# A change to a kernel

A Trainium2 kernel in Tile for eight cores. Each change is traced through the code before it is run; then its result is given, and at the end why.

## The inputs

From the reference program:

~~~python
kernel_name = 'mk_adj_resnorm_d4_adj_r2_50ebd6'
~~~

The reference program's inputs, by name, type and shape, before any split over the cores:

~~~text
x: bfloat16 [2048, 256]
adj: bfloat16 [2048, 2048]
L0_gnn_t: bfloat16 [1]
L0_gnn_weight: bfloat16 [256, 256]
L2_gnn_Wq: bfloat16 [256, 2048]
L2_gnn_Wk: bfloat16 [256, 2048]
L2_gnn_Wv: bfloat16 [256, 2048]
L2_gnn_Wout: bfloat16 [2048, 256]
L3_gnn_weight: bfloat16 [256, 256]
L3_gnn_bias: bfloat16 [256]
~~~

## The kernel

This version passes the check below. Parts that the changes do not touch are left out, as marked.

~~~python
import numpy as np
import ml_dtypes
import concourse.bass as bass
import concourse.tile as tile
from concourse import mybir
BF = mybir.dt.bfloat16
F32 = mybir.dt.float32
ALU = mybir.AluOpType
ACTF = mybir.ActivationFunctionType
GROUPS = [list(range(8))]
EPS = 1e-5
ORD = [(rh, 2 * c2 + cc_) for c2 in range(4) for rh in range(2) for cc_ in range(2)]
ESHIFT = 40.0
INV_LO, INV_HI = 1e-30, 2e-9
def input_shard_spec():
    return {"L2_gnn_Wout": (("core_a", "core_b", "hbm"), None)}
def kernel(tc, ins, outs):
    nc = tc.nc
    out = outs[0]
    ident_np = np.eye(128, dtype=np.float32).astype(ml_dtypes.bfloat16)
    sel_np = np.zeros((128, 2, 4, 128), np.float32)
    for p in range(128):
# ... lines 23 to 28 left out
    def dep(later, earlier):
        tc.add_manual_dep(later.ins, earlier.ins.name,
                          mybir.DependencyInfo(mybir.DependencyClass.Sync, mybir.DependencyReason.DATA),
                          reason="dma order")
    with tc.sbuf_pool(name="sb", bufs=1) as sb, tc.sbuf_pool(name="wk", bufs=3) as wk, \
            tc.psum_pool(name="ps", bufs=1) as ps:
        def T(shape, name, dt=BF, tag=None):
            return sb.tile(shape, dt, name=name, tag=tag or name)
        def bank(tag, dt=F32, bufs=1):
            return ps.tile([128, 512] if dt == F32 else [128, 1024], dt, name=f"bank_{tag}", tag=tag, bufs=bufs)
        pid = nc.sync.partition_id()
        ident = T([128, 128], "ident")
        adjR = [T([128, 2048], f"adjR{t}", tag="r3" + "ab"[t]) for t in range(2)]
        xs = T([128, 2, 8, 256], "xs", tag="r0")
        xo = T([128, 2, 256], "xo")
        W0 = T([128, 2, 256], "W0")
        W3 = T([128, 2, 256], "W3")
        tt = T([128, 1], "tt")
        Wq = T([128, 2, 2048], "Wq")
        Wk = T([128, 2, 2048], "Wk")
        Wv = T([128, 2, 2048], "Wv", tag="r4")
        Wo = T([128, 2, 256], "Wo")
        sel = T([128, 2, 4, 128], "sel")
        biasb = T([128, 256], "biasb")
        adj = ins["adj"]
        x = ins["x"]
        xv = x[:, :].rearrange("(p h c) d -> p h c d", h=2, c=8)
        nc.scalar.dma_start(out=ident[:], in_=ident_d[:, :])
        nc.scalar.dma_start(out=xs[:, 0, 0:4], in_=xv[:, 0, 0:4])
        nc.scalar.dma_start(out=xs[:, 0, 4:6], in_=xv[:, 0, 4:6])
        aown = adj[bass.ds(pid * 256, 256), :].rearrange("(p t) m -> t p m", t=2)
        xown = x[bass.ds(pid * 256, 256), :].rearrange("(p t) m -> p t m", t=2)
        for nt in range(2):
            nc.sync.dma_start(out=adjR[nt][:], in_=aown[nt])
        nc.sync.dma_start(out=xs[:, 0, 6:8], in_=xv[:, 0, 6:8])
        nc.sync.dma_start(out=xs[:, 1], in_=xv[:, 1])
        nc.sync.dma_start(out=tt[:], in_=ins["L0_gnn_t"][None, :].to_broadcast([128, 1]))
        nc.sync.dma_start(out=xo[:], in_=xown)
        nc.sync.dma_start(out=W0[:], in_=ins["L0_gnn_weight"][:, :].rearrange("(k p) e -> p k e", p=128))
        nc.sync.dma_start(out=Wo[:], in_=ins["L2_gnn_Wout"][:, :].rearrange("(k p) e -> p k e", p=128))
        nc.sync.dma_start(out=Wv[:], in_=ins["L2_gnn_Wv"][:, :].rearrange("(k p) e -> p k e", p=128))
        wkv = ins["L2_gnn_Wk"][:, :].rearrange("(k p) e -> p k e", p=128)
        nc.sync.dma_start(out=Wk[:, :, 0:512], in_=wkv[:, :, 0:512])
        wqv = ins["L2_gnn_Wq"][:, :].rearrange("(k p) (v t e) -> t p k v e", p=128, v=4, t=2)
        Wqv = Wq[:].rearrange("p k (v t e) -> p t k v e", v=4, t=2)
        def load_wq(t):
            return [nc.sync.dma_start(out=Wqv[:, t, k], in_=wqv[t][:, k]) for k in range(2)]
        load_wq(0)
        nc.sync.dma_start(out=W3[:], in_=ins["L3_gnn_weight"][:, :].rearrange("(k p) e -> p k e", p=128))
        late1 = [nc.sync.dma_start(out=Wk[:, :, 512:2048], in_=wkv[:, :, 512:2048])] + load_wq(1)
        x1s = T([128, 2, 258], "x1s")
        x1g = [T([128, 8, 258], f"x1g{t}", tag=f"rx{t}") for t in range(2)]
        ETo = T([128, 4, 16, 64], "ETo", tag="r5")
        ETg = [T([128, 8, 16, 64], f"ETg{q}") for q in range(4)]
        recvP = T([128, 8, 256], "recvP")
        recvA = T([128, 4, 256], "recvA")
        recvB = T([128, 4, 256], "recvB")
        x3s = T([128, 2, 256], "x3s")
        x3g = [T([128, w, 256], f"x3g{t}") for t, w in enumerate((8, 4, 4))]
        hs = T([128, 2, 256], "hs")
        cen = T([128, 2, 256], "cen")
        W3c = T([128, 2, 256], "W3c")
# ... lines 91 to 96 left out
        for _ in range(11):
            nc.tensor.matmul(pw[:], lhsT=wz[:, 0:128], rhs=wz[:], start=True, stop=True)
        mhalf = T([128, 2], "mhalf", F32)
        phalf = T([128, 2], "phalf", F32)
# ... lines 101 to 103 left out
        ones2 = T([128, 128], "ones2")
        nc.gpsimd.memset(mhalf[:], -0.5)
        nc.gpsimd.memset(phalf[:], 0.5)
        nc.gpsimd.memset(esh[:], ESHIFT)
        nc.gpsimd.memset(ones[:], 1.0)
        nc.gpsimd.memset(onesf[:], 1.0)
        nc.gpsimd.memset(ones2[:], 1.0)
        nc.gpsimd.memset(x1s[:, :, 256:257], 1.0)
        nc.gpsimd.memset(x1s[:, :, 257:258], 0.0)
        nc.gpsimd.memset(epsb[:], EPS)
        nc.gpsimd.memset(cen[:], -1.0 / 256.0)
        for k in range(2):
            blk = cen[:, k, k * 128:k * 128 + 128]
            nc.gpsimd.tensor_tensor(blk, blk, ident[:], ALU.add)
        ttf = T([128, 1], "ttf", F32)
        omt = T([128, 1], "omt", F32)
        def vec_copy(o, i):
            nc.vector.tensor_copy(o, i)
        def act_copy(o, i):
            nc.scalar.copy(o, i)
        def stats_a(v, lo=0, hi=128):
            st = wk.tile([128, 6], F32, name="ln_st")
            mv = wk.tile([128, 2], F32, name="ln_mv")
            rstd = wk.tile([128, 1], F32, name="ln_rstd")
            nc.vector.bn_stats(st[lo:hi], v)
            nc.vector.bn_aggr(mv[lo:hi], st[lo:hi])
            nc.vector.tensor_scalar(rstd[lo:hi], mv[lo:hi, 1:2], EPS, None, ALU.add)
            def fin():
                nc.gpsimd.tensor_tensor(rstd[lo:hi], rstd[lo:hi], mhalf[lo:hi, 0:1], ALU.pow)
                return mv[lo:hi, 0:1], rstd[lo:hi]
            return fin
        def stats_s(v, lo=0, hi=128, eps=None):
            st = wk.tile([128, 6], F32, name="ln_st")
            mv = wk.tile([128, 2], F32, name="ln_mv")
            rstd = wk.tile([128, 1], F32, name="ln_rstd")
            nc.vector.bn_stats(st[lo:hi], v)
            nc.vector.bn_aggr(mv[lo:hi], st[lo:hi])
            nc.scalar.activation(rstd[lo:hi], mv[lo:hi, 1:2], ACTF.Sqrt, bias=epsb[lo:hi] if eps is None else eps)
            def fin():
                nc.vector.reciprocal(rstd[lo:hi], rstd[lo:hi])
                return mv[lo:hi, 0:1], rstd[lo:hi]
            return fin
        def norm(o, v, m, r):
            return nc.vector.tensor_scalar(o, v, m, r, ALU.subtract, ALU.mult)
        shared = [g[:] for g in x1g] + [e[:] for e in ETg] + [recvP[:], recvA[:], recvB[:]] + [g[:] for g in x3g] + [g[:] for g in yg]
        with tc.collective(replica_groups=GROUPS, shared_outs=shared, sems=17) as cc:
            sem = list(cc.sems)
            def gather(dst, src, pat, **kw):
                s = sem.pop(0)
                r = cc.remote_dma_broadcast_einops(dst, src, remote_sem=s, repeat=pat, **kw)
                cc.wait_inc(s, 16, acquire=[dst])
                return cc.last_trigger
            def exchange(dst, src):
                s = sem.pop(0)
                cc.remote_dma_broadcast_einops(dst, src, remote_sem=s, rearrange="R (S i) j d -> S (R i) j d")
                cc.wait_inc(s, 16, acquire=[dst])
            def exchange_rows(dst, srcs):
                s = sem.pop(0)
                for q, src in enumerate(srcs):
                    cc.remote_dma_broadcast_einops(dst[64 * q:64 * q + 64], src, remote_sem=s, rearrange="R (S i) j d -> S (i j) R d")
                cc.wait_inc(s, 16 * len(srcs), acquire=[dst])
            ET = mybir.EngineType
            with tc.manual_schedule(engines={ET.PE, ET.DVE, ET.Activation, ET.Pool}):
                adjT = T([128, 16, 256], "adjT", tag="rA")
                adjTv = adjT[:].rearrange("p (a r b) n -> p r a b n", a=4, r=2)
                adjTi = adjT[:].rearrange("p (g e k t) n -> p t e g k n", g=2, e=2, k=2)
                cnt = T([128, 2], "cnt", F32)
                rcnt = T([128, 2], "rcnt", F32)
                inc = T([128, 2, 2048], "inc", tag="r2")
                sd = T([128, 2, 128], "sd", tag="x3T")
                sB = T([128, 256], "sB", tag="ys")
                xoT = T([128, 2, 256], "xoT", F32)
                zT = T([128, 2, 256], "zT")
                pz = [bank(f"O{i}") for i in range(4)]
                def adj_tr(nt, rh, ev):
                    pt = bank("A", BF, 3)
                    for c in range(8):
                        nc.tensor.transpose(pt[:, c * 128:c * 128 + 128], adjR[nt][:, 8 * rh + c::16], ident[:])
                    return lambda: ev(adjTv[:, rh, :, :, nt * 128:nt * 128 + 128], pt[:].rearrange("p (a b n) -> p a b n", a=4, b=2))
                def count(nt):
                    nc.vector.tensor_scalar(inc[:, nt, :], adjR[nt][:, :], 0.0, 0.0, ALU.is_gt, ALU.add,
                                            accum_out=cnt[:, nt:nt + 1])
                    nc.vector.tensor_scalar(rcnt[:, nt:nt + 1], cnt[:, nt:nt + 1], 1e-24, None, ALU.max)
                    nc.gpsimd.tensor_tensor(rcnt[:, nt:nt + 1], rcnt[:, nt:nt + 1], mhalf[:, 0:1], ALU.pow)
                def scale_b(pb):
                    for nt in range(2):
                        nc.vector.tensor_scalar(sd[:, nt, :], ident[:], rcnt[:, nt:nt + 1], None, ALU.mult)
                    nc.tensor.matmul(pb, lhsT=ones2[:], rhs=sd[:].rearrange("p t n -> p (t n)"), start=True, stop=True)
                    nc.vector.tensor_copy(sB[:], pb)
                def inc_mask(t):
                    nc.vector.tensor_scalar(incT[t][:].rearrange("p (g e k) n -> p (g e k) n", g=2, e=2),
                                            adjT[:, t::2, :], 0.0, None, ALU.is_gt)
                def inc_half(t, e):
                    return incT[t][:].rearrange("p (g e k) n -> p e g k n", g=2, e=2)[:, e]
                def inc_mul(eng, t, e):
                    for g in range(2):
                        o = inc_half(t, e)[:, g]
                        eng.tensor_tensor(o, o, sB[:, None, :].to_broadcast([128, 2, 256]), ALU.mult)
                def inc_add(eng, t, e):
                    o = inc_half(t, e)
                    for g in range(2):
                        eng.tensor_tensor(o[:, g], o[:, g], adjTi[:, t, e, g], ALU.add)
                def l0(nt, rh, c0=0, c1=8):
                    for c in range(c0, c1):
                        for dt in range(2):
                            nc.tensor.matmul(pz[2 * nt + dt][:, 0:128], lhsT=xs[:, rh, c, dt * 128:dt * 128 + 128],
                                             rhs=adjT[:, ORD.index((rh, c)), nt * 128:nt * 128 + 128],
                                             start=(rh == 0 and c == 0), stop=(rh == 1 and c == 7))
                def z_out(nt):
                    sl = slice(nt * 128, nt * 128 + 128)
                    for dt in range(2):
                        nc.vector.scalar_tensor_tensor(zT[:, dt, sl], pz[2 * nt + dt][:, 0:128], ttf[:], xoT[:, dt, sl], ALU.mult, ALU.add)
                def y_mm(nt):
                    py = bank("M") if nt == 0 else bank("O0")
                    nc.tensor.matmul(py[:, 0:256], lhsT=ident[:], rhs=xo[:, nt, :], start=True, stop=False)
                    for dt in range(2):
                        nc.tensor.matmul(py[:, 0:256], lhsT=zT[:, dt, nt * 128:nt * 128 + 128], rhs=W0[:, dt, :], start=False, stop=(dt == 1))
                    return py
                def exp_adj(q):
                    nc.scalar.activation(ETo[:, q], adjT[:, :, 64 * q:64 * q + 64], ACTF.Exp, scale=2.0, bias=esh[:])
                def mask_adj(q):
                    eq = wk.tile([128, 16, 64], BF, name="eq", bufs=1)
                    nc.vector.tensor_scalar(eq[:], adjT[:, :, 64 * q:64 * q + 64], 0.0, None, ALU.not_equal)
                    nc.vector.tensor_tensor(ETo[:, q], ETo[:, q], eq[:], ALU.mult)
                gat = []
                def send_e(q):
                    for lo, hi in ([(0, 4), (4, 16)] if q == 0 else [(0, 16)]):
                        gat.append(gather(ETg[q][:, :, lo:hi, :], ETo[:, q, lo:hi, :], "R p k i -> S p R k i"))
                WvT = None
                def wvt(c2, ev):
                    pt = bank("A", BF, 3) if c2 < 3 else bank("M", BF)
                    for cc_ in range(2):
                        c = 2 * c2 + cc_
                        for dpt in range(2):
                            for dt in range(2):
                                o = cc_ * 512 + dpt * 256 + dt * 128
                                nc.tensor.transpose(pt[:, o:o + 128],
                                                    Wv[:, dt, c * 256 + dpt * 128:c * 256 + dpt * 128 + 128], ident[:])
                    ev(WvT[:, 2 * c2:2 * c2 + 2], pt[:].rearrange("p (c a b) -> p c a b", c=2, a=2))
                def wvo_at(dt, c2):
                    if c2 < 2:
                        return Wvo[:, dt, c2]
                    return Wv[:, dt, 512 * c2:512 * c2 + 512].rearrange("p (c e) -> p c e", c=2)
                def wvo(c2, dt, pw, ev):
                    for cc_ in range(2):
                        c = 2 * c2 + cc_
                        for dpt in range(2):
                            nc.tensor.matmul(pw[:, cc_ * 256:cc_ * 256 + 256], lhsT=WvT[:, c, dpt, dt * 128:dt * 128 + 128],
                                             rhs=Wo[:, dpt, :], start=(dpt == 0), stop=(dpt == 1))
                    ev(wvo_at(dt, c2), pw[:].rearrange("p (c e) -> p c e", c=2))
                def send_x1(t):
                    for e in range(2):
                        gather(x1g[t][:, 4 * e:4 * e + 4, :], x1s[e::2, t, :], "R (i k) d -> S (R i) k d", sizes={"k": 4})
                e0 = adj_tr(0, 0, act_copy)
                e1 = adj_tr(0, 1, vec_copy)
                e0()
                count(0)
                e1()
                l0(0, 0, 0, 4)
                e2 = adj_tr(1, 0, act_copy)
                e2()
                e3 = adj_tr(1, 1, act_copy)
                e3()
                count(1)
                l0(0, 0, 4, 8)
                l0(1, 0)
                incT = [T([128, 8, 256], f"incT{h}", tag="r3" + "ab"[h]) for h in range(2)]
                inc_mask(0)
                pt = bank("M", BF)
                for dt in range(2):
                    for nt in range(2):
                        nc.tensor.transpose(pt[:, dt * 256 + nt * 128: dt * 256 + nt * 128 + 128],
                                            xo[:, nt, dt * 128:dt * 128 + 128], ident[:])
                pb = bank("A", F32, 3)
                scale_b(pb[:, 0:256])
                nc.vector.tensor_copy(ttf[:], tt[:])
                nc.vector.tensor_scalar(omt[:], ttf[:], -1.0, 1.0, ALU.mult, ALU.add)
                nc.scalar.activation(xoT[:], pt[:, 0:512].rearrange("p (a b) -> p a b", a=2), ACTF.Copy, scale=omt[:])
                inc_mul(nc.vector, 0, 0)
                inc_add(nc.gpsimd, 0, 0)
                l0(0, 1)
                z_out(0)
                exp_adj(0)
                exp_adj(1)
                l0(1, 1, 0, 5)
                y0 = y_mm(0)
                l0(1, 1, 5, 8)
                inc_mul(nc.vector, 0, 1)
                fin0 = stats_a(y0[:, 0:256])
                z_out(1)
                m0, r0 = fin0()
                ln0 = norm(x1s[:, 0, 0:256], y0[:, 0:256], m0, r0)
                send_x1(0)
                WvT = T([128, 8, 2, 256], "WvT", tag="r0")
                wvt(0, act_copy)
                y1 = y_mm(1)
                inc_add(nc.vector, 0, 1)
                fin1 = stats_a(y1[:, 0:256])
                wvt(1, act_copy)
                inc_mask(1)
                m1, r1 = fin1()
                ln1 = norm(x1s[:, 1, 0:256], y1[:, 0:256], m1, r1)
                send_x1(1)
                for d in late1:
                    dep(d, ln1)
                wvt(2, act_copy)
                wvt(3, act_copy)
                for e in range(2):
                    inc_mul(nc.vector, 1, e)
                    inc_add(nc.vector, 1, e)
                Wvo = T([128, 2, 2, 2, 256], "Wvo")
                for dt in range(2):
                    wvo(0, dt, bank(("O3", "O0")[dt]), act_copy)
                exp_adj(2)
                exp_adj(3)
                mask_adj(0)
                send_e(0)
                x2o = T([128, 2, 256], "x2o")
                x2T = T([128, 2, 256], "x2T")
                rdeg = T([128, 2], "rdeg", F32)
                p1 = [bank(f"O{1 + nt}") for nt in range(2)]
                for t in range(2):
                    for e in range(2):
                        for nt in range(2):
                            for k in range(4):
                                nc.tensor.matmul(p1[nt][:, 0:257], lhsT=inc_half(t, e)[:, k % 2, k // 2, nt * 128:nt * 128 + 128],
                                                 rhs=x1g[t][:, 4 * e + k, 0:257], start=(t + e + k == 0), stop=(t + e + k == 5))
                nb = 0
                for c2 in range(1, 3):
                    for dt in range(2):
                        wvo(c2, dt, bank(("O3", "M", "O0")[nb % 3]), act_copy)
                        nb += 1
                lns = []
                for nt in range(2):
                    v = wk.tile([128, 256], F32, name="v")
                    lns.append((v, p1[nt], *[wk.tile([128, w], F32, name=nm) for w, nm in ((6, "ln_st"), (2, "ln_mv"), (1, "ln_rstd"))]))
                def l1_ops(nt):
                    v, p, st, mv, rstd = lns[nt]
                    nc.vector.reciprocal(rdeg[:, nt:nt + 1], p[:, 256:257])
                    yield
                    nc.vector.scalar_tensor_tensor(v[:], p[:, 0:256], rdeg[:, nt:nt + 1], x1s[:, nt, 0:256], ALU.mult, ALU.add)
                    yield
                    nc.vector.bn_stats(st[:], v[:])
                    yield
                    nc.vector.bn_aggr(mv[:], st[:])
                    yield
                    nc.vector.tensor_scalar(rstd[:], mv[:, 1:2], EPS, None, ALU.add)
                    nc.gpsimd.tensor_tensor(rstd[:], rstd[:], mhalf[:, 0:1], ALU.pow)
                    yield
                    norm(x2o[:, nt, :], v[:], mv[:, 0:1], rstd[:])
# ... lines 354 to 358 left out
                def x2_tr(nt):
                    pt = bank("A", BF, 3)
                    for dt in range(2):
                        nc.tensor.transpose(pt[:, dt * 128:dt * 128 + 128], x2o[:, nt, dt * 128:dt * 128 + 128], ident[:])
                    vec_copy(x2T[:, :, nt * 128:nt * 128 + 128], pt[:, 0:256].rearrange("p (a b) -> p a b", a=2))
                x2_tr(0)
                w30 = []
                wvo(3, 0, bank("M"), lambda o, i: w30.append((o, i)))
                x2_tr(1)
                act_copy(*w30[0])
                wvo(3, 1, bank("O3"), act_copy)
                adjC = None
                def center_w_mm():
                    pw = bank("O0")
                    for dt in range(2):
                        for k in range(2):
                            nc.tensor.matmul(pw[:, dt * 256:dt * 256 + 256], lhsT=cen[:, k, dt * 128:dt * 128 + 128],
                                             rhs=W3[:, k, :], start=(k == 0), stop=(k == 1))
                    return lambda: act_copy(W3c[:], pw[:].rearrange("p (a b) -> p a b", a=2))
                KT = [T([128, 8, 256], f"KT{t}", tag="r3" + "ab"[t]) for t in range(2)]
                QT = T([128, 2, 2048], "QT", tag="r2")
                Vp = [T([128, 8, 257], f"Vp{rh}", tag=f"rx{rh}") for rh in range(2)]
                for rh in range(2):
                    nc.gpsimd.memset(Vp[rh][:, :, 256:257], 1.0)
                def proj_t(W, dst, c2, dpt, ev):
                    pk = bank("A", F32, 3)
                    for cc_ in range(2):
                        c = 2 * c2 + cc_
                        for dt in range(2):
                            nc.tensor.matmul(pk[:, cc_ * 256:cc_ * 256 + 256],
                                             lhsT=W[:, dt, c * 256 + dpt * 128:c * 256 + dpt * 128 + 128],
                                             rhs=x2T[:, dt, :], start=(dt == 0), stop=(dt == 1))
                    ev(dst[dpt][:, 2 * c2:2 * c2 + 2, :], pk[:].rearrange("p (c r) -> p c r", c=2))
                def proj_q(q, dpt, ev):
                    pk = bank("A", F32, 3)
                    for v in range(4):
                        c = 2 * v + q // 2
                        for dt in range(2):
                            nc.tensor.matmul(pk[:, v * 128:v * 128 + 128],
                                             lhsT=Wq[:, dt, c * 256 + dpt * 128:c * 256 + dpt * 128 + 128],
                                             rhs=x2T[:, dt, :].rearrange("p (t r h u) -> p h t r u", t=2, r=8, h=2)[:, q % 2],
                                             start=(dt == 0), stop=(dt == 1))
                    ev(QT[:, dpt, q * 512:q * 512 + 512].rearrange("p (x t v) -> p v t x", t=2, v=4),
                       pk[:].rearrange("p (v t x) -> p v t x", v=4, t=2))
                def proj_v(c2, rh, ev):
                    pk = bank("A", F32, 3)
                    for dt in range(2):
                        nc.tensor.matmul(pk[:], lhsT=x2T[:, dt, rh * 128:rh * 128 + 128], rhs=wvo_at(dt, c2), start=(dt == 0), stop=(dt == 1))
                    ev(Vp[rh][:, 2 * c2:2 * c2 + 2, 0:256], pk[:].rearrange("p (c e) -> p c e", c=2))
# ... lines 408 to 419 left out
                def rows(q):
                    return q // 2, 64 * (q % 2), 64 * (q % 2) + 64
                def add_heads(pm, q):
                    rv = recvB if q == 3 else recvA
                    nc.tensor.matmul(pm[:, 0:256], lhsT=ident[:], rhs=x2o[:, 1, :], start=True, stop=False)
                    for j in range(4):
                        nc.tensor.matmul(pm[:, 0:256], lhsT=sel[:, q % 2, j, :], rhs=rv[:, j, :], start=False, stop=(j == 3))
                def add_heads_t(q, pts, ev):
                    b = q - 2
                    rv = recvB if b else recvA
                    rc = slice(64 * b, 64 * b + 64)
                    for dt in range(2):
                        dc = slice(dt * 128, dt * 128 + 128)
                        nc.tensor.matmul(pts[dt], lhsT=x2o[:, 1, dc], rhs=ident[:, rc], start=True, stop=False)
                        for j in range(4):
                            nc.tensor.matmul(pts[dt], lhsT=rv[:, j, dc], rhs=sel[:, b, j, rc], start=False, stop=(j == 3))
                    for dt in range(2):
                        ev(vT[b][:, dt, :], pts[dt])
                def residual(lo, hi, nt, v, m, r):
                    rs = wk.tile([128, 1], F32, name="rs")
                    nc.vector.tensor_tensor(rs[lo:hi], r, sdeg[lo:hi, nt:nt + 1], ALU.mult)
                    norm(x3o[lo:hi, :], v, m, rs[lo:hi])
                    nc.gpsimd.tensor_tensor(xb[lo:hi, nt, :], x3o[lo:hi, :], bs[lo:hi, nt, :], ALU.add)
                def x3_tr(nt, tag, hi=128):
                    pt = bank(tag, BF, 3 if tag == "A" else 1)
                    for dt in range(2):
                        nc.tensor.transpose(pt[:, dt * hi:dt * hi + hi], x3s[0:hi, nt, dt * 128:dt * 128 + 128], ident[0:hi, 0:hi])
                    act_copy(x3T[:, :, 0:hi], pt[:, 0:2 * hi].rearrange("p (a b) -> p a b", a=2))
                def times_w(aT, W, tag, lo=0, hi=128):
                    ph = bank(tag, F32, 3 if tag == "A" else 1)
                    for dt in range(2):
                        nc.tensor.matmul(ph[lo:hi, 0:256], lhsT=aT[:, dt, :], rhs=W[:, dt, :], start=(dt == 0), stop=(dt == 1))
                    return ph
                def send_h(piece):
                    if piece == 0:
                        gather(x3g[0][:], hs[:, 0, :], "R p d -> S p R d")
                    else:
                        gather(x3g[piece][:], hs[64 * piece - 64:64 * piece, 1, :], "R (k i) d -> S (R i) k d", sizes={"k": 4})
# ... lines 458 to 478 left out
                def score(q, n, between=None):
                    rh, c = ORD[n]
                    S = bank("A", F32, 3)
# ... lines 482 to 484 left out
                    ex = wk.tile([128, 512], BF, name="ex")
                    P = wk.tile([128, 512], BF, name="P", bufs=8)
# ... lines 487 to 497 left out
                def range_check(qs):
                    w = 4 * len(qs)
                    r = rsum[:, qs[0]:qs[-1] + 1, :].rearrange("p q j -> p (q j)")
                    nc.vector.scalar_tensor_tensor(bad[:, 0:w], r, INV_LO, r, ALU.max, ALU.not_equal)
                    nc.vector.scalar_tensor_tensor(bad[:, w:2 * w], r, INV_HI, r, ALU.min, ALU.not_equal)
                def count_bad(w, pf):
                    nc.tensor.matmul(pf, lhsT=ones[:], rhs=bad[:, 0:w], start=True, stop=True)
                def unsafe(k):
                    return nc.values_load(flag[0:1, k:k + 1].bitcast(I32), min_val=0, max_val=0x7fffffff)
                Ob = {}
                def pv1(q, n, P, j):
                    rh, c = ORD[n]
                    nc.tensor.matmul(Ob[q][j][:, 0:257], lhsT=P[:, j::4], rhs=Vp[rh][:, c, :], start=(n == 0), stop=(n == 15))
                def pv(q, n, P):
                    if n == 0:
                        Ob[q] = [bank(f"O{j}") for j in range(4)]
                    for j in range(4):
                        pv1(q, n, P, j)
                    if n == 15:
                        for j in range(4):
                            nc.vector.reciprocal(rsum[:, q, j:j + 1], Ob[q][j][:, 256:257])
                        if q == 2:
                            range_check([0, 1, 2])
                        for j in range(4):
                            normalise(q, j)
                def normalise(q, j, dve=None):
                    o = partB[:, j, :] if q == 3 else partA[:, q, j, :]
                    rs = rsum[:, q, j:j + 1]
                    if j % 2 if dve is None else dve:
                        nc.vector.tensor_scalar(o, Ob[q][j][:, 0:256], rs, None, ALU.mult)
                    else:
                        nc.scalar.activation(o, Ob[q][j][:, 0:256], ACTF.Copy, scale=rs)
                def softmax_with_max(q, row, j, late):
                    for r in range(8):
                        nc.sync.dma_start(out=fbA[16 * r:16 * r + 16, 0, :], in_=adj[bass.ds(row + 2 * j + 256 * r, 16, step=8), :])
                    qx = wk.tile([128, 2, 128], BF, name="qx", bufs=1)
# ... lines 534 to 538 left out
                    for b in range(4):
                        S = bank(tag)
# ... lines 541 to 550 left out
                    mx = wk.tile([128, 1], F32, name="mx")
                    sm = wk.tile([128, 1], F32, name="sm")
# ... lines 553 to 563 left out
                    O = bank(tag)
# ... lines 565 to 568 left out
                def add_x3(jt):
                    nc.tensor.matmul(py[jt][:, 0:256], lhsT=ident[:], rhs=xb[:, jt, :], start=False, stop=(jt == 1))
                def agg(jt, piece, lo=0, hi=8):
                    s0, w = ((0, 8), (8, 4), (12, 4))[piece]
                    for k in range(lo, min(w, hi)):
                        nc.tensor.matmul(py[jt][:, 0:256], lhsT=adjC[:, s0 + k, jt::2], rhs=x3g[piece][:, k, :],
                                         start=(piece == 0 and k == 0), stop=(jt == 0 and piece == 2 and k == w - 1))
                w3c_out = center_w_mm()
                for dpt in range(2):
                    proj_t(Wk, KT, 0, dpt, act_copy if dpt else vec_copy)
                for dpt in range(2):
                    proj_q(0, dpt, act_copy if dpt else vec_copy)
                w3c_out()
                for rh in range(2):
                    proj_v(0, rh, act_copy if rh else vec_copy)
                bg = []
                def step():
                    while bg:
                        try:
                            next(bg[0])
                            return
                        except StopIteration:
                            bg.pop(0)
                pend = []
                def check_a():
                    pd = bank("M")
                    for jt in range(2):
                        nc.tensor.matmul(pd[:, jt:jt + 1], lhsT=csum[:, jt::2], rhs=onesf[:], start=True, stop=True)
                    count_bad(24, pd[0:1, 4:28])
                    nc.vector.tensor_reduce(flag[0:1, 0:1], pd[0:1, 4:28], mybir.AxisListType.X, ALU.max)
                    vec_copy(deg[:], pd[:, 0:2])
                    nc.gpsimd.tensor_tensor(dis[:], deg[:], mhalf[:], ALU.pow)
                    nc.gpsimd.tensor_tensor(sdeg[:], deg[:], phalf[:], ALU.pow)
                    nc.gpsimd.tensor_scalar(epsd[:], deg[:], EPS, None, ALU.mult)
                    for nt in range(2):
                        nc.gpsimd.tensor_scalar(bs[:, nt, :], biasb[:], sdeg[:, nt:nt + 1], None, ALU.mult)
                def branch_a():
                    nonlocal fbS, fbA, fbT, PT, hsum
                    fbS = T([128, 2048], "fbS", F32, tag="Wq")
                    fbA = T([128, 2, 2048], "fbA", tag="Wk")
                    fbT = T([128, 2048], "fbT", F32, tag="r0")
                    PT = T([128, 16, 128], "PT", tag="r5")
                    with tc.If(unsafe(0) != 0):
                        with tc.For_i(0, 2, 1) as fq:
                            with tc.For_i(0, 4, 1) as fj:
                                softmax_with_max(fq, fq * 128, fj, False)
                        with tc.For_i(0, 4, 1) as fj:
                            softmax_with_max(2, 1, fj, False)
                    exchange_rows(recvP[:], [partA[:, q] for q in range(2)])
                    exchange(recvA[:], partA[:, 2])
                    hsum = T([128, 4, 256], "hsum", F32, tag="ETg0")
                for q in range(4):
                    for n in range(16):
# ... lines 622 to 624 left out
                        if q == 0 and n in (2, 5, 9):
                            for dpt in range(2):
                                proj_t(Wk, KT, {2: 1, 5: 2, 9: 3}[n], dpt, act_copy if dpt else vec_copy)
                        if q == 0 and n in (3, 6, 10):
                            for rh in range(2):
                                proj_v({3: 1, 6: 2, 10: 3}[n], rh, act_copy if rh else vec_copy)
                        if q == 0 and n == 10:
                            adjC = T([128, 16, 256], "adjC", tag="rA")
                            late = []
                            acol = adj[:, bass.ds(pid * 256, 256)]
                            late.append(nc.sync.dma_start(out=adjC[:, 0:8, :], in_=acol.rearrange("(r p t) j -> t p r j", t=2, p=128)[0]))
                            ahi = acol.rearrange("(r s i t) j -> r t i s j", r=8, t=2, s=8)
                            for r in range(8):
                                late.append(nc.sync.dma_start(out=adjC[16 * r:16 * r + 16, 8:16, :], in_=ahi[r, 1]))
                            late.append(nc.sync.dma_start(out=sel[:], in_=sel_d[:, :].rearrange("p (b j m) -> p b j m", b=2, j=4)))
                            late.append(nc.sync.dma_start(out=biasb[:], in_=ins["L3_gnn_bias"][None, :].to_broadcast([128, 256])))
                            for d in late:
                                dep(d, gat[-1])
                        if q == 0 and n == 15:
                            partA = T([128, 3, 4, 256], "partA", tag="r4")
                        if q < 3 and n in (12, 14):
                            proj_q(q + 1, (n - 12) // 2, vec_copy)
                        if q == 1 and n == 4:
                            csum = T([128, 256], "csum", F32)
                            nc.gpsimd.tensor_tensor(csum[:], adjC[:, 0, :], adjC[:, 1, :], ALU.add)
                            for kt in range(2, 16):
                                nc.gpsimd.tensor_tensor(csum[:], csum[:], adjC[:, kt, :], ALU.add)
                        pend.append((q, n, score(q, n, {(3, 3): check_a, (3, 5): branch_a}.get((q, n)))))
                        if q == 3 and n >= 14:
                            if n == 14:
# ... lines 655 to 662 left out
                        if q == 3 and n == 7:
                            bg.append(tail01())
                        if n < 12:
                            step()
# ... lines 667 to 673 left out
                normalise(3, 2)
                normalise(3, 3, False)
                while bg:
                    step()
                pm2 = bank("M")
                add_heads(pm2, 2)
                range_check([3])
                py = [bank("A", F32, 3), bank("A", F32, 3)]
                pf = bank("A", F32, 3)
                count_bad(8, pf[0:1, 0:8])
                add_heads_t(2, [pm2[:, 256:320], pm2[:, 320:384]], act_copy)
                agg(0, 0, 0, 6)
                normalise(3, 1)
# ... lines 687 to 691 left out
                junk = T([128, 1], "junk", F32)
                nc.scalar.activation(junk[:], epsb[:], ACTF.Sqrt)
                v2 = pm2[0:64, 0:256]
                m2, r2 = stats_a(v2, 0, 64)()
                h2 = times_w(vT[0], W3c, "A", 0, 64)
                nc.vector.tensor_scalar(hs[0:64, 1, :], h2[0:64, 0:256], r2, dis[0:64, 1:2], ALU.mult, ALU.mult)
                agg(0, 0, 6, 8)
                pm3 = bank("O2")
                add_heads(pm3, 3)
                v3 = pm3[64:128, 0:256]
                add_heads_t(3, [bank("O3")[:, 0:64], bank("O1")[:, 0:64]], act_copy)
                h3 = times_w(vT[1], W3c, "O0", 64, 128)
                fin3 = stats_s(v3, 64, 128)
                send_h(1)
                m3, r3 = fin3()
                nc.vector.tensor_scalar(hs[64:128, 1, :], h3[64:128, 0:256], r3, dis[64:128, 1:2], ALU.mult, ALU.mult)
                send_h(2)
                residual(0, 64, 1, v2, m2, r2)
# ... lines 710 to 724 left out
~~~

## The check

Each version is built for the chip and then run in the instruction-level simulator with its race detector on. The run must end, and the outputs must be finite and agree with the reference within bounds. A version can fail by a data race, a semaphore race, a deadlock, NaN or inf, wrong values, a read of memory that it has not written, or a refusal by the build. The simulator fills memory that was never written with NaN and refuses most reads of bytes that still belong to an earlier tile. Tile gives a tile its slot at its first write; tiles of one tag take their slots in the order in which the code first writes them, while other ready work may be reordered; a deadlock over slots is found when the kernel is built.

## Change 1, to the kernel above

~~~diff
--- before.py
+++ after.py
@@ -65,17 +65,19 @@
         nc.sync.dma_start(out=tt[:], in_=ins["L0_gnn_t"][None, :].to_broadcast([128, 1]))
         nc.sync.dma_start(out=xo[:], in_=xown)
         nc.sync.dma_start(out=W0[:], in_=ins["L0_gnn_weight"][:, :].rearrange("(k p) e -> p k e", p=128))
+        wvv = ins["L2_gnn_Wv"][:, :].rearrange("(k p) e -> p k e", p=128)
+        nc.sync.dma_start(out=Wv[:, :, 0:1024], in_=wvv[:, :, 0:1024])
+        nc.sync.dma_start(out=Wv[:, :, 1024:2048], in_=wvv[:, :, 1024:2048])
         nc.sync.dma_start(out=Wo[:], in_=ins["L2_gnn_Wout"][:, :].rearrange("(k p) e -> p k e", p=128))
-        nc.sync.dma_start(out=Wv[:], in_=ins["L2_gnn_Wv"][:, :].rearrange("(k p) e -> p k e", p=128))
         wkv = ins["L2_gnn_Wk"][:, :].rearrange("(k p) e -> p k e", p=128)
         nc.sync.dma_start(out=Wk[:, :, 0:512], in_=wkv[:, :, 0:512])
         wqv = ins["L2_gnn_Wq"][:, :].rearrange("(k p) (v t e) -> t p k v e", p=128, v=4, t=2)
         Wqv = Wq[:].rearrange("p k (v t e) -> p t k v e", v=4, t=2)
         def load_wq(t):
             return [nc.sync.dma_start(out=Wqv[:, t, k], in_=wqv[t][:, k]) for k in range(2)]
-        load_wq(0)
-        nc.sync.dma_start(out=W3[:], in_=ins["L3_gnn_weight"][:, :].rearrange("(k p) e -> p k e", p=128))
-        late1 = [nc.sync.dma_start(out=Wk[:, :, 512:2048], in_=wkv[:, :, 512:2048])] + load_wq(1)
+        late1 = load_wq(0)
+        late1.append(nc.sync.dma_start(out=W3[:], in_=ins["L3_gnn_weight"][:, :].rearrange("(k p) e -> p k e", p=128)))
+        late1.append(nc.sync.dma_start(out=Wk[:, :, 512:2048], in_=wkv[:, :, 512:2048]))
         x1s = T([128, 2, 258], "x1s")
         x1g = [T([128, 8, 258], f"x1g{t}", tag=f"rx{t}") for t in range(2)]
         ETo = T([128, 4, 16, 64], "ETo", tag="r5")
@@ -172,22 +174,27 @@
                 inc = T([128, 2, 2048], "inc", tag="r2")
                 sd = T([128, 2, 128], "sd", tag="x3T")
                 sB = T([128, 256], "sB", tag="ys")
-                xoT = T([128, 2, 256], "xoT", F32)
+                xoT = T([128, 2, 256], "xoT")
+                W0s = T([128, 2, 2, 256], "W0s", tag="Wvo")
                 zT = T([128, 2, 256], "zT")
                 pz = [bank(f"O{i}") for i in range(4)]
                 def adj_tr(nt, rh, ev):
                     pt = bank("A", BF, 3)
                     for c in range(8):
                         nc.tensor.transpose(pt[:, c * 128:c * 128 + 128], adjR[nt][:, 8 * rh + c::16], ident[:])
-                    return lambda: ev(adjTv[:, rh, :, :, nt * 128:nt * 128 + 128], pt[:].rearrange("p (a b n) -> p a b n", a=4, b=2))
+                    o, i = adjTv[:, rh, :, :, nt * 128:nt * 128 + 128], pt[:].rearrange("p (a b n) -> p a b n", a=4, b=2)
+                    if isinstance(ev, tuple):
+                        return [lambda h=h, f=f: f(o[:, 2 * h:2 * h + 2], i[:, 2 * h:2 * h + 2]) for h, f in enumerate(ev)]
+                    return lambda: ev(o, i)
                 def count(nt):
                     nc.vector.tensor_scalar(inc[:, nt, :], adjR[nt][:, :], 0.0, 0.0, ALU.is_gt, ALU.add,
                                             accum_out=cnt[:, nt:nt + 1])
                     nc.vector.tensor_scalar(rcnt[:, nt:nt + 1], cnt[:, nt:nt + 1], 1e-24, None, ALU.max)
                     nc.gpsimd.tensor_tensor(rcnt[:, nt:nt + 1], rcnt[:, nt:nt + 1], mhalf[:, 0:1], ALU.pow)
-                def scale_b(pb):
-                    for nt in range(2):
-                        nc.vector.tensor_scalar(sd[:, nt, :], ident[:], rcnt[:, nt:nt + 1], None, ALU.mult)
+                def scale_d(nt):
+                    nc.vector.tensor_scalar(sd[:, nt, :], ident[:], rcnt[:, nt:nt + 1], None, ALU.mult)
+                def scale_b():
+                    pb = bank("A", F32, 3)[:, 0:256]
                     nc.tensor.matmul(pb, lhsT=ones2[:], rhs=sd[:].rearrange("p t n -> p (t n)"), start=True, stop=True)
                     nc.vector.tensor_copy(sB[:], pb)
                 def inc_mask(t):
@@ -195,14 +202,12 @@
                                             adjT[:, t::2, :], 0.0, None, ALU.is_gt)
                 def inc_half(t, e):
                     return incT[t][:].rearrange("p (g e k) n -> p e g k n", g=2, e=2)[:, e]
-                def inc_mul(eng, t, e):
-                    for g in range(2):
-                        o = inc_half(t, e)[:, g]
-                        eng.tensor_tensor(o, o, sB[:, None, :].to_broadcast([128, 2, 256]), ALU.mult)
-                def inc_add(eng, t, e):
-                    o = inc_half(t, e)
-                    for g in range(2):
-                        eng.tensor_tensor(o[:, g], o[:, g], adjTi[:, t, e, g], ALU.add)
+                def inc_mul(eng, t, e, g):
+                    o = inc_half(t, e)[:, g]
+                    eng.tensor_tensor(o, o, sB[:, None, :].to_broadcast([128, 2, 256]), ALU.mult)
+                def inc_add(eng, t, e, g):
+                    o = inc_half(t, e)[:, g]
+                    eng.tensor_tensor(o, o, adjTi[:, t, e, g], ALU.add)
                 def l0(nt, rh, c0=0, c1=8):
                     for c in range(c0, c1):
                         for dt in range(2):
@@ -211,13 +216,15 @@
                                              start=(rh == 0 and c == 0), stop=(rh == 1 and c == 7))
                 def z_out(nt):
                     sl = slice(nt * 128, nt * 128 + 128)
-                    for dt in range(2):
-                        nc.vector.scalar_tensor_tensor(zT[:, dt, sl], pz[2 * nt + dt][:, 0:128], ttf[:], xoT[:, dt, sl], ALU.mult, ALU.add)
-                def y_mm(nt):
-                    py = bank("M") if nt == 0 else bank("O0")
+                    vec_copy(zT[:, 0, sl], pz[2 * nt][:, 0:128])
+                    act_copy(zT[:, 1, sl], pz[2 * nt + 1][:, 0:128])
+                def y_mm(nt, tag):
+                    py = bank(tag)
                     nc.tensor.matmul(py[:, 0:256], lhsT=ident[:], rhs=xo[:, nt, :], start=True, stop=False)
-                    for dt in range(2):
-                        nc.tensor.matmul(py[:, 0:256], lhsT=zT[:, dt, nt * 128:nt * 128 + 128], rhs=W0[:, dt, :], start=False, stop=(dt == 1))
+                    for k, a in enumerate((xoT, zT)):
+                        for dt in range(2):
+                            nc.tensor.matmul(py[:, 0:256], lhsT=a[:, dt, nt * 128:nt * 128 + 128], rhs=W0s[:, k, dt, :],
+                                             start=False, stop=(k + dt == 2))
                     return py
                 def exp_adj(q):
                     nc.scalar.activation(ETo[:, q], adjT[:, :, 64 * q:64 * q + 64], ACTF.Exp, scale=2.0, bias=esh[:])
@@ -254,68 +261,78 @@
                 def send_x1(t):
                     for e in range(2):
                         gather(x1g[t][:, 4 * e:4 * e + 4, :], x1s[e::2, t, :], "R (i k) d -> S (R i) k d", sizes={"k": 4})
-                e0 = adj_tr(0, 0, act_copy)
-                e1 = adj_tr(0, 1, vec_copy)
-                e0()
+                e0a, e0b = adj_tr(0, 0, (act_copy, vec_copy))
+                e1 = adj_tr(0, 1, act_copy)
+                e0a()
+                e0b()
+                e1()
                 count(0)
-                e1()
                 l0(0, 0, 0, 4)
                 e2 = adj_tr(1, 0, act_copy)
                 e2()
-                e3 = adj_tr(1, 1, act_copy)
+                e3 = adj_tr(1, 1, vec_copy)
+                count(1)
+                scale_d(0)
                 e3()
-                count(1)
                 l0(0, 0, 4, 8)
                 l0(1, 0)
                 incT = [T([128, 8, 256], f"incT{h}", tag="r3" + "ab"[h]) for h in range(2)]
+                scale_d(1)
                 inc_mask(0)
-                pt = bank("M", BF)
+                nc.gpsimd.tensor_copy(ttf[:], tt[:])
+                nc.gpsimd.tensor_scalar(omt[:], ttf[:], -1.0, 1.0, ALU.mult, ALU.add)
+                l0(0, 1, 0, 2)
+                scale_b()
+                l0(0, 1, 2, 8)
+                inc_mul(nc.vector, 0, 0, 0)
+                pt = bank("A", BF, 3)
                 for dt in range(2):
                     for nt in range(2):
                         nc.tensor.transpose(pt[:, dt * 256 + nt * 128: dt * 256 + nt * 128 + 128],
                                             xo[:, nt, dt * 128:dt * 128 + 128], ident[:])
-                pb = bank("A", F32, 3)
-                scale_b(pb[:, 0:256])
-                nc.vector.tensor_copy(ttf[:], tt[:])
-                nc.vector.tensor_scalar(omt[:], ttf[:], -1.0, 1.0, ALU.mult, ALU.add)
-                nc.scalar.activation(xoT[:], pt[:, 0:512].rearrange("p (a b) -> p a b", a=2), ACTF.Copy, scale=omt[:])
-                inc_mul(nc.vector, 0, 0)
-                inc_add(nc.gpsimd, 0, 0)
-                l0(0, 1)
+                nc.scalar.activation(W0s[:, 1], W0[:], ACTF.Copy, scale=ttf[:])
+                nc.gpsimd.tensor_scalar(W0s[:, 0], W0[:], omt[:], None, ALU.mult)
                 z_out(0)
-                exp_adj(0)
-                exp_adj(1)
+                act_copy(xoT[:], pt[:, 0:512].rearrange("p (a b) -> p a b", a=2))
                 l0(1, 1, 0, 5)
-                y0 = y_mm(0)
+                y0 = y_mm(0, "M")
                 l0(1, 1, 5, 8)
-                inc_mul(nc.vector, 0, 1)
+                inc_mul(nc.vector, 0, 0, 1)
+                inc_add(nc.gpsimd, 0, 0, 0)
                 fin0 = stats_a(y0[:, 0:256])
                 z_out(1)
+                exp_adj(0)
+                inc_mul(nc.vector, 0, 1, 0)
                 m0, r0 = fin0()
                 ln0 = norm(x1s[:, 0, 0:256], y0[:, 0:256], m0, r0)
                 send_x1(0)
+                inc_mul(nc.vector, 0, 1, 1)
                 WvT = T([128, 8, 2, 256], "WvT", tag="r0")
                 wvt(0, act_copy)
-                y1 = y_mm(1)
-                inc_add(nc.vector, 0, 1)
+                y1 = y_mm(1, "O0")
                 fin1 = stats_a(y1[:, 0:256])
+                inc_add(nc.vector, 0, 0, 1)
+                inc_add(nc.vector, 0, 1, 0)
+                inc_add(nc.vector, 0, 1, 1)
                 wvt(1, act_copy)
-                inc_mask(1)
                 m1, r1 = fin1()
                 ln1 = norm(x1s[:, 1, 0:256], y1[:, 0:256], m1, r1)
                 send_x1(1)
+                inc_mask(1)
                 for d in late1:
                     dep(d, ln1)
                 wvt(2, act_copy)
                 wvt(3, act_copy)
-                for e in range(2):
-                    inc_mul(nc.vector, 1, e)
-                    inc_add(nc.vector, 1, e)
                 Wvo = T([128, 2, 2, 2, 256], "Wvo")
-                for dt in range(2):
-                    wvo(0, dt, bank(("O3", "O0")[dt]), act_copy)
-                exp_adj(2)
-                exp_adj(3)
+                inc_mul(nc.vector, 1, 0, 0)
+                inc_add(nc.gpsimd, 1, 0, 0)
+                inc_mul(nc.vector, 1, 0, 1)
+                inc_add(nc.vector, 1, 0, 1)
+                for g in range(2):
+                    inc_mul(nc.vector, 1, 1, g)
+                    inc_add(nc.vector, 1, 1, g)
+                for q in range(1, 4):
+                    exp_adj(q)
                 mask_adj(0)
                 send_e(0)
                 x2o = T([128, 2, 256], "x2o")
@@ -325,11 +342,11 @@
                 for t in range(2):
                     for e in range(2):
                         for nt in range(2):
-                            for k in range(4):
+                            for k in (0, 2, 1, 3):
                                 nc.tensor.matmul(p1[nt][:, 0:257], lhsT=inc_half(t, e)[:, k % 2, k // 2, nt * 128:nt * 128 + 128],
                                                  rhs=x1g[t][:, 4 * e + k, 0:257], start=(t + e + k == 0), stop=(t + e + k == 5))
                 nb = 0
-                for c2 in range(1, 3):
+                for c2 in range(3):
                     for dt in range(2):
                         wvo(c2, dt, bank(("O3", "M", "O0")[nb % 3]), act_copy)
                         nb += 1
@@ -638,6 +655,7 @@
                                 late.append(nc.sync.dma_start(out=adjC[16 * r:16 * r + 16, 8:16, :], in_=ahi[r, 1]))
                             late.append(nc.sync.dma_start(out=sel[:], in_=sel_d[:, :].rearrange("p (b j m) -> p b j m", b=2, j=4)))
                             late.append(nc.sync.dma_start(out=biasb[:], in_=ins["L3_gnn_bias"][None, :].to_broadcast([128, 256])))
+                            late += load_wq(1)
                             for d in late:
                                 dep(d, gat[-1])
                         if q == 0 and n == 15:
~~~

### Trace

1. Hunks in order.
 - Loads: `Wv` (tag r4) arrives in two column halves, before `Wo`. `load_wq(0)` and `W3` join `late1`; `load_wq(1)` leaves it.
 - `xoT` becomes bf16. New `W0s` [128,2,2,256] takes tag "Wvo". `adj_tr` may split its evacuation over two engines. `scale_b` splits into `scale_d` and `scale_b`, which allocates its own bank A. `inc_mul`/`inc_add` take one `g` each.
 - `z_out` becomes plain copies; `y_mm` gets a tag and four products with `W0s`.
 - Main sequence: reordered on PE, DVE, ACT and Pool. The `xo` transposes move from bank M to A; `wvo(0,…)` moves after the p1 matmuls; `exp_adj(1)` moves later.
 - p1's `k` order is (0,2,1,3); the `wvo` loop is `range(3)`; `load_wq(1)` joins `late` at q=0, n=10.

2. Loads. The halves 0:1024 and 1024:2048 cover all of `Wv`, and `wvv` is defined on the line above its use. `load_wq` returns a list of two, so `late1` holds 2+1+1 = 4 DMAs, each given `dep(d, ln1)`. Could `ln1` need one of them? `ln1` needs y1, hence `xo`, `W0`, `xs`, `adjR`, `tt`; none is in the list. No cycle.

3. Late `Wq`. `Wqv` has t as the middle factor of (v t e), so t selects columns with c = 2v+t. `proj_q` reads c = 2v + q//2: q=0,1 use t=0, q=2,3 use t=1. `proj_q(q + 1,…)` first asks for q=2 at loop q=1, n=12, after the load is written at q=0, n=10. The loads touch columns disjoint from those `proj_q(0)` and `proj_q(1)` read. They wait on `gat[-1]`, as does `adjC`, whose data Pool already reads at q=1, n=4. `fbS` on tag Wq is written at (3,5), later than `proj_q(3)` at q=2. The unseen lines 622–624 may hold further sends; nothing printed makes those sends depend on t=1.

4. Split evacuation. `o` is [p, a=4, b=2, 128], and c = 2a+b, so `o[:, 0:2]` is c 0..3 and `o[:, 2:4]` is c 4..7; `i` is cut identically. The lambdas bind h and f by default argument, and two are unpacked into `e0a, e0b`. Question: do ACT and DVE read one PSUM bank at once? The Trainium skill says even two reads of one bank and quadrant by different engines collide. Both reads are of one tile, though, and Tile orders any same-bank pair of two engines within a tensor, so `e0b` waits for `e0a`. ACT does not wait for `e0b` before `e1`, so that order makes no cycle.

5. Bank A, three slots. Tenants: e0 (s1), e1 (s2), e2 (s3), e3 (s1), scale_b (s2), xo transposes (s3), wvt(0) (s1), wvt(1) (s2), wvt(2) (s3).
 - e3's transposes need `e0a` and `e0b` done; PE first runs `l0(0,0,0,4)`, which needs `e0a` only. Both precede on their engines.
 - scale_b needs `e1` (ACT). The xo transposes need `e2` (ACT).
 - wvt(0) needs `e3`, early on DVE; wvt(1) needs the `sB` copy; wvt(2) needs the `xoT` copy on ACT, which comes before wvt(0)'s own copy.
 Every release lies earlier in its engine's order.

6. DVE order: e0b, count(0), count(1), scale_d(0), e3, scale_d(1), inc_mask(0), sB copy, inc_mul(0,0,0), z_out(0). `scale_d(0)` waits for Pool's pow, which waits only for count(0). `inc_mask(0)` reads all of `adjT`'s even rows: e0 to e3 are all issued. It writes incT0 in slot r3a after adjR[0]'s transposes and count, all written before `incT` is created. The `sB` copy needs PE's scale_b, behind `l0(0,0,4,8)`, `l0(1,0)` and `l0(0,1,0,2)`, which need only e0b, e2 and e1. No loop.

7. Pool order: pow, pow, `ttf`, `omt`, `W0s[:, 0]`, inc_add(0,0,0), fin0's pow. The new Pool operands are all SBUF: `tt` to fp32 `ttf`, `omt` from two immediates, and `W0` with a [128,1] fp32 scalar. inc_add(0,0,0) needs inc_mul(0,0,0), earlier on DVE. ACT's `W0s[:, 1]` uses `ttf` as a pointer scale, written before it. PE waits for both halves in `y_mm(0)`; neither needs a later PE instruction.

8. Values of y. Formerly z = t·(Ax) + (1−t)·x, times W0. Now k=0 pairs `xoT` with (1−t)W0 and k=1 pairs `zT` with t·W0, plus the identity term. `W0s[:, 0]` is written with `omt`, `W0s[:, 1]` with `ttf`, so the pairing agrees. `stop=(k + dt == 2)` holds only at k=1, dt=1, the last. The transposes put xo block (nt,dt) at dt*256+nt*128, matching `a[:, dt, nt*128…]`. Rounding moves from z to scaled bf16 weights and operands, of the same relative size; small.

9. l0 groups. For pz[0], pz[1]: (0,0,0–4), (0,0,4–8), (0,1,0–2), (0,1,2–8). Start at rh=0,c=0 and stop at rh=1,c=7 survive. Each of O0..O3 holds one group, so no `first_mm` clears another's bits. `z_out(0)` follows the last piece. y1 reuses O0 only after `z_out(0)`'s DVE read; y0 uses M.

10. incT coverage. t=0 muls: (0,0),(0,1),(1,0),(1,1); adds: (0,0) on Pool, then (0,1),(1,0),(1,1) on DVE. t=1: (0,0) mul then Pool add; (0,1); then (1,0),(1,1). Each half-row is masked, multiplied and added exactly once, mul first. `inc_half(t,e)[:, g]` and `adjTi[:, t, e, g]` are both [128,2,256]. Pool and DVE touch a different e or g, or are ordered by tile tracking.

11. Does `W0s` outlive its slot? `Wvo` is created after `y_mm(1, "O0")` is written, and its first write is now the copy in `wvo(0,…)`, later than those matmuls on PE. Same bytes per partition, 2048. The slot wait goes backwards only. `WvT` in r0 follows `l0(1,1,5,8)`, the last read of `xs`.

12. p1 and wvo. In p1, t+e+k = 0 occurs first and = 5 only at (1,1,3), the last in order (0,2,1,3); both operands are indexed by the same k. The wvo banks run O3, M, O0, O3, M, O0: O3's former tenant pz[3] is read by `z_out(1)`, M's is wvt(3), O0's is y1, all earlier. `wvo(2)` writes `Wv` columns 1024:1536 in place, after wvt(2)'s transposes. `proj_v(0,…)` reads `Wvo[:, dt, 0]` after the loop. p1 waits for x1g, sent before any moved instruction needs p1.

13. exp_adj: q=0, then 1..3, all before the printed `mask_adj(0)` and `send_e(0)`; no ETo quarter is skipped. The rest of the mask/send sequence is left out (lines 622–624).

14. Weighing. No printed order closes a cycle, every new buffer is written before use, flags and indices agree, and SBUF does not grow. The riskiest new access is the shared read of bank A by `e0a` on ACT and `e0b` on DVE; Tile's same-bank ordering within one tensor closes it. Next is `W0s` on Wvo's slot, closed by `y1 = y_mm(1, "O0")` preceding `Wvo = T(…)`. The forecast is a pass.

Verdict before the run: it passes the check (chance of passing: 88 in 100).

### Result

The version passed the check.

## Why change 1 passed

A near version deadlocked:

~~~text
concourse.bass_interp.DeadlockException: Deadlock detected!
Tile W0s_205 (needed by I-322, InstActivation from kernel.py::293) is waiting for a slot of tag 'recvP' of pool 'sb' (bufs=1); all of that tag's slots are held by recvP_145.
If the tiles on a line above must be live at the same time, raise bufs= for their tag or give some of them another tag.
Core 0, ins I-133, InstDMACopy from kernel.py::77 deadlocked waiting for instruction I-405, InstTensorScalarPtr from kernel.py::149 to complete in instruction I-133
Core 0, ins I-134, InstDMACopy from kernel.py::77 deadlocked waiting for instruction I-405, InstTensorScalarPtr from kernel.py::149 to complete in instruction I-134
[cut]
~~~

From that version to this one:

~~~diff
--- before.py
+++ after.py
@@ -176,5 +176,5 @@
                 sB = T([128, 256], "sB", tag="ys")
                 xoT = T([128, 2, 256], "xoT")
-                W0s = T([128, 2, 2, 256], "W0s", tag="recvP")
+                W0s = T([128, 2, 2, 256], "W0s", tag="Wvo")
                 zT = T([128, 2, 256], "zT")
                 pz = [bank(f"O{i}") for i in range(4)]
~~~

The place most likely to break is the slot that `W0s` borrows. Its tag "Wvo" has one slot, and the two tiles follow each other. Both `W0s` halves are written before `y0 = y_mm(0, "M")`, and the last readers are the matmuls of `y1 = y_mm(1, "O0")`. `Wvo = T([128, 2, 2, 2, 256], "Wvo")` comes later and is first written by `wvo(0, …)`, after p1's matmuls. The slot wait therefore only runs backwards.

The near version differs in one line, `tag="recvP"`. Its message says `W0s_205` waits for a slot held by `recvP_145`. `recvP` is named in `shared` and handed to `shared_outs=shared` before `W0s` is written, which is likely where it takes the slot. Its data arrives only in `exchange_rows(recvP[:], …)` in `branch_a` at (3, 5). Those values depend on y, and y depends on `W0s`: a cycle. The waiting copies I-133 and I-134 are likely late `Wq` loads, held by `dep(d, ln1)`, with I-405 likely `ln1`.

The deciding rule is the message's and the stated slot rule: with bufs=1, the earlier tile must be released before the later one's first write.

The trace in hindsight. The forecast was right. Step 11 decided it: `W0s` is read out before `Wvo` is first written. Its "Same bytes per partition, 2048" is false. `W0s` is 2·2·256 bf16, 2048 bytes, while `Wvo` is 2·2·2·256 bf16, 4096 bytes. The slot already had 4096, so the conclusion of no growth stands.

Step 14 ranked the split read of bank A first and the slot second; the near run shows the slot is where a one-line change deadlocks. Steps 3 and 13 noted left-out lines; step 13 left the remaining mask and send order open. The result settles, for the simulator, that order and the moved `Wq` loads. Bank timing on a chip was not run.

To carry over. When a scratch tile borrows a single-slot tag, check that whichever of the tag's two tiles is first written earlier has its last use before the other's first write. In the near run, the slot of a tile passed in `shared_outs` before the scratch tile's write and used later was not free.
